# A change to a kernel

A Trainium2 kernel in raw Bass. Each change is traced through the code before it is run; then its result is given, and at the end why.

## The inputs

The reference program's inputs, by name, type and shape:

~~~text
L0_attn_x: float32 [8, 512, 128]
L0_attn_Wq: float32 [128, 128]
L0_attn_bq: float32 [128]
L0_attn_Wk: float32 [128, 128]
L0_attn_bk: float32 [128]
L0_attn_Wv: float32 [128, 128]
L0_attn_bv: float32 [128]
L0_attn_Wp: float32 [128, 128]
L0_attn_bp: float32 [128]
L0_attn_lambda_q1: float32 [8, 1, 8]
L0_attn_lambda_k1: float32 [8, 1, 8]
L0_attn_lambda_q2: float32 [8, 1, 8]
L0_attn_lambda_k2: float32 [8, 1, 8]
L0_ffn_router_weight: float32 [8, 128]
L0_ffn_ff_pre_act_weight: float32 [8, 512, 128]
L0_ffn_gate_weight: float32 [8, 512, 128]
L0_ffn_ff_post_act_weight: float32 [8, 128, 512]
L1_attn_W_K: float32 [16, 64, 128]
L1_attn_W_Q: float32 [16, 64, 128]
L1_attn_W_V: float32 [16, 64, 128]
L1_attn_W_O: float32 [128, 1024]
L1_ffn_router_w: float32 [128, 8]
L1_ffn_router_bias: float32 []
L1_ffn_gate_w: float32 [8, 128, 64]
L1_ffn_up_w: float32 [8, 128, 64]
L1_ffn_down_w: float32 [8, 64, 128]
L1_ffn_s_gate_w: float32 [128, 256]
L1_ffn_s_up_w: float32 [128, 256]
L1_ffn_s_down_w: float32 [256, 128]
~~~

## The kernel

This version passes the check below. Parts that the changes do not touch are left out, as marked.

~~~python
from collections import Counter
import numpy as np
import concourse.bass as bass
from concourse import mybir
from concourse.alu_op_type import AluOpType as ALU
F32 = mybir.dt.float32
F32R = mybir.dt.float32r
BF16 = mybir.dt.bfloat16
I32 = mybir.dt.int32
U32 = mybir.dt.uint32
ACT = mybir.ActivationFunctionType
AX = mybir.AxisListType
NB = 8
NT = 32
E = 8
# ... lines 16 to 42 left out
UNITS = [(b, r, qb) for b in range(NB) for r in range(8) for qb in (3, 0, 2, 1)]
NU = len(UNITS)
# ... lines 45 to 51 left out
    def wait_ge(self, sem, value):
        if value > self.seen.get(sem.name, 0):
            self.e.wait_ge(sem, value)
            self.seen[sem.name] = value
class Signal:
    def __init__(self, nc, name, marks, step=1):
        self.sem = nc.alloc_semaphore(name)
        self.marks = list(marks)
        self.value = {m: step * (i + 1) for i, m in enumerate(self.marks)}
        self.no = {m: i for i, m in enumerate(self.marks)}
        self.step = step
        self.n = 0
    def inc(self, *mark):
        assert self.marks[self.n] == mark, (self.sem.name, self.marks[self.n], mark)
        self.n += 1
        return self.sem, self.step
    def at(self, *mark):
        return self.sem, self.value[mark]
# ... lines 70 to 73 left out
    def inc(self):
        self.n += 1
        return self.sem, 1
    def last(self):
        return self.sem, self.n
class Load:
    def __init__(self, nc, name):
        self.sem = nc.alloc_semaphore(name)
        self.n = 0
    def inc(self):
        self.n += 1
        return self.sem, 16
    def at(self, n):
        return self.sem, 16 * n
def schedule():
# ... lines 89 to 94 left out
        if kind in "qk":
# ... lines 96 to 99 left out
    def add(kind, *key):
        units.append((kind, key))
        for k in EMPTIED.get(kind, ()):
            units.append((k, key))
# ... lines 104 to 138 left out
    def table(h):
        for kind in ("table", "spans", "lines", "rows_of"):
# ... lines 141 to 195 left out
        if at in (9, 13):
# ... lines 197 to 209 left out
    for n, more in enumerate(([("k", 1)], [("low", "k", 1)], [("v", 1), ("zero", 1)], [])):
# ... lines 211 to 287 left out
    def qk_weights():
# ... lines 289 to 381 left out
    add("outward", NP_ - 1)
# ... lines 383 to 386 left out
    def beside_round(k, b):
        if k == 2 and b > 0:
            add("op1", b - 1)
        if k == 5 and b + 1 < NB:
            add("turn1", b + 1)
        if k == 7 and b > 0:
# ... lines 393 to 398 stand in the diff
                add("v1", to, n // 2, n % 2)
    def after_round(k, b):
        if k == 2 and b + 1 < NB:
            add("ln", "c", b + 1)
        if k == 3 and b + 1 < NB:
            add("apply", "c", b + 1)
        if b > 0:
            if k == 5:
                add("ln", "d", b - 1)
            elif k == 6:
                add("apply", "d", b - 1)
            elif k == 11:
                add("likely", "d", b - 1)
            elif k == 12:
                add("bias", b - 1)
                add("top", "d", b - 1)
            elif k == 13:
# ... lines 416 to 423 stand in the diff
        yield
        add("apply", "d", NB - 1)
        yield
        add("rturn1", NB - 1)
        yield
        add("logits", "d", NB - 1)
        yield
        add("likely", "d", NB - 1)
        add("bias", NB - 1)
        add("top", "d", NB - 1)
# ... lines 434 to 441 stand in the diff
        b, k = x // 16, x % 16
        u, p, z = 2 * x, 2 * x - 2, (x - 3) // 2
        now, old = x < NU // 2, 0 <= p < NU
        if now:
            if k == 8 and b + 2 < NB:
                back = returned(b + 2)
            add("scores1", u)
            add("scores1", u + 1)
            add("soft", u)
            add("exp1", u, 0)
            r = 8 * b + k // 2 + 1
            if k % 2 == 0 and r < 8 * NB:
                add("heads", r // 8, r % 8, 0)
# ... lines 455 to 466 left out
        if x % 2 and 0 <= z < NU // 4:
            for kb in range(4):
                add("values", z, kb)
# ... lines 470 to 475 left out
        if old:
            add("turnp", p + 1, 0)
            add("turnp", p + 1, 1)
        if now:
            for _ in range(2):
# ... lines 481 to 497 stand in the diff
def program(nc, T, out):
    order = schedule()
    def of(*kinds):
        if len(kinds) == 1:
            return [key for kind, key in order if kind == kinds[0]]
        return [(kind, *key) for kind, key in order if kind in kinds]
    PE, DVE, ACTE, POOL, SP = (Engine(e) for e in (nc.tensor, nc.vector, nc.scalar, nc.gpsimd, nc.sync))
    V, S, G, M, Q = nc.vector, nc.scalar, nc.gpsimd, nc.tensor, nc.sync
    def sb(name, shape, dt=F32):
        return nc.alloc_sbuf_tensor(name, shape, dt)
    def dram(name, shape, dt=F32):
        return nc.dram_tensor(name, shape, dt, kind="Internal").ap()
    def whole(t):
        return t[tuple(slice(None) for _ in t.shape)]
    ar1 = sb("ar1", [128, 16384])
    ar2 = sb("ar2", [128, 8192])
# ... lines 514 to 518 left out
    ar1r, ar2r = all_r[:, 0:16384], all_r[:, 16384:24576]
# ... lines 520 to 522 left out
    identr = nc.alloc_sbuf_tensor("identr", [128, 128], F32R)
    identf = identr[:, :].bitcast(F32)
# ... lines 525 to 531 left out
    lam = sb("lam", [8, 4, 8])
# ... lines 533 to 535 left out
    xnT = [sb(f"xnT{i}", [128, 512]) for i in range(2)]
# ... lines 537 to 539 left out
    bank = [nc.alloc_psum_tensor(f"bank{i}", [128, 512], F32) for i in range(4)]
    pS = [nc.alloc_psum_tensor(f"pS{i}", [128, 1024], F32) for i in range(2)]
    misc = bank[3]
# ... lines 543 to 548 left out
    rd, rp, rsrt, rg, rq, rpx, rsel, rw, rpos, rf0, rf1 = (rr[:, n] for n in range(11))
# ... lines 550 to 569 left out
    gw1, uw1, dw1 = sb("gw1", [128, 768]), sb("uw1", [128, 768]), sb("dw1", [128, 6, 128])
    rt1, rb1 = sb("rt1", [128, E]), sb("rb1", [128, 1])
    nm1, den1, rd1 = (sb(n, [128, 8]) for n in ("nm1", "den1", "rd1"))
    xT4 = sb("xT4", [128, 4096])
# ... lines 574 to 600 left out
    sg = [ar1[:, 4096 + 256 * i:4352 + 256 * i] for i in range(4)]
    eo = [ar1[:, 5120 + 256 * i:5376 + 256 * i] for i in range(2)]
    wx_rows = T["wx"].rearrange("e p m f -> (e p) (m f)")
    row_bank = bank[2]
    pg = [pS[i // 2][:, 512 * (i % 2):512 * (i % 2) + 512] for i in range(4)]
    po = [bank[0], bank[1]]
    gat = [[ar2[:, 6656 + 256 * i + 128 * n:6784 + 256 * i + 128 * n] for n in range(2)] for i in range(NGR)]
    wqk = [res[:, :], oT[:, :]] + [att[i][:, :, :].rearrange("p t d -> p (t d)") for i in range(2)]
    zT = ar2[:, 0:4096].rearrange("p (r n) -> p r n", r=8)
    v1 = [ar1[:, 4096 * i:4096 * i + 4096].rearrange("p (k f) -> p k f", k=4) for i in range(2)]
    yT = [[ar1[:, 8192 + 1024 * i + 512 * a:8704 + 1024 * i + 512 * a] for a in range(2)] for i in range(2)]
    pr_, pr_r = ([a[:, 10240 + 512 * i:10752 + 512 * i] for i in range(7)] + [c[:, 7680:8192]]
                 for a, c in ((ar1, ar2), (ar1r, ar2r)))
# ... lines 614 to 622 stand in the diff
        return slice(4 * b, 4 * b + 4)
    def over(a, b):
        return a[:, B4(b), None].broadcast_to([128, 4, E])
    def flat(a, b):
        return a[:, B4(b), :].rearrange("p t e -> p (t e)")
    def every(a):
        return a[:, :, None].broadcast_to([128, E, NT])
# ... lines 630 to 637 stand in the diff
    for kind, key in order:
        if kind == "k" and key == (0,):
            continue
        if kind == "heads" and keys_apart(*key):
# ... lines 642 to 653 stand in the diff
    def misc_free(*use):
        if use not in misc_before:
            return s_full.sem, 0
        was = misc_before[use]
        if use[0] == "place" and was[0] == "shift":
            was = misc_before[was]
        return (s_mact if was in s_mact.value else s_mdve).at(*was)
    s_id = Signal(nc, "consts", [(n,) for n in ("zero_id", "ones", "half", "identf", "zrow", "mask0",
# ... lines 662 to 709 left out
    s_key = Signal(nc, "keys1", [k for k in of("heads") if keys_apart(*k)])
    s_key_taken = Signal(nc, "keys1_taken", s_key.marks)
    s_s1 = Signal(nc, "scores1", [(u, a) for (u,) in of("scores1") for a in range(2)])
    s_m1 = Signal(nc, "maxima1", s_s1.marks)
    s_e1 = Signal(nc, "exps1", s_s1.marks)
    s_r1 = Signal(nc, "recips1", of("norm"))
    s_p1 = Signal(nc, "probs1", [(u, a) for (u,) in of("norm") for a in range(2)])
    s_t1 = Signal(nc, "probs_turned", of("turnp"))
    s_ta = Signal(nc, "turned_by_act", [k for k in of("turnp") if k[1] == 0])
    s_td = Signal(nc, "turned_by_dve", [k for k in of("turnp") if k[1] == 1])
    s_v = Signal(nc, "values1", of("values"))
    s_z = Signal(nc, "z_taken", [k for k in of("values") if k[1] == 3])
    s_w1 = Signal(nc, "gates1", of("weigh1"))
# ... lines 723 to 734 stand in the diff
    a_dq, a_dk, a_dm, a_st, a_ones, a_ms, a_eo = (
        [Load(nc, f"a_{n}{i}") for i in range(2)] for n in ("dq", "dk", "dm", "st", "ones", "ms", "eo"))
    a_zero = [Load(nc, f"a_zero{b}") for b in range(NB)]
# ... lines 738 to 743 stand in the diff
        return a_sc[sc_ring(b)].at(8 if b == NB - 1 else 8 * (b // 2 + 1))
    def list_of(b):
        return int(b >= EARLY)
    def weights_col(p):
        h, w, n = PASSES[p]
        return n if w == 256 else PAIRS[h] + n
# ... lines 750 to 763 left out
    XN = {"p": "turn", "c": "turn1"}
    xn_users = [(XN[k[1]], k[2]) for k in of("apply", "scale") if k[1] in XN and (k[0] == "apply" or k[3] == 0)]
    def xn_free(stage, b):
        n = xn_users.index((XN[stage], b))
        return s_full.at(*xn_users[n - 1]) if n else (s_full.sem, 0)
    def low_done(what, b):
        return s_kfree.at(0) if (what, b) == ("k", 0) else s_mdve.at(what, b)
    def keys_done(b, r):
        return (s_key_taken if keys_apart(b, r, 1) else s_mdve).at(*((b, r, 1) if keys_apart(b, r, 1)
                                                                     else ("heads", b, r, 1)))
    def hidden_last(p):
        return s_hid.at(p, 3)
    def x_done(b, stage):
        if stage == "r":
            return s_mdve.at("op", b)
        if stage == "c":
            return s_comb.at(b, 3)
        return s_mdve.at("op1", b)
    def sync_program():
        def load(sem, dst, src):
            Q.dma_start(dst, src).then_inc(*sem.inc())
        def begin():
            load(a_x[0], x[:, 0:4, :], xin[:, 0:4, :])
            for dst, src in ((w0, "W0"), (bqk, "bqk"), (bvp, "bvp"), (lam, "lam")):
# ... lines 788 to 791 left out
        def late(n):
            if n == 0:
                SP.wait_ge(*stacked(0))
                SP.wait_ge(*stacked(1))
# ... lines 796 to 804 left out
        def qk_weights(a):
            if a == 0:
                SP.wait_ge(*low_done("k", NB - 1))
            elif a == 1:
                SP.wait_ge(*s_full.at("fin", NG - 1))
            else:
                SP.wait_ge(*s_full.at("at", NB - 4 + a))
            load(a_wqk, wqk[a], T["wqk1"][a])
        def q_rows(b):
            i = b % 2
            if b >= 2:
                SP.wait_ge(*stacked(4 * b - 5))
            SP.wait_ge(*s_hi.at("q", b))
            Q.dma_start(dq[i][:, 0:8, :], qkp[0][:, 0, :]).then_inc(*a_dq[i].inc())
            SP.wait_ge(*low_done("q", b))
            Q.dma_start(dq[i][:, 8:16, :], qkp[0][:, 1, :]).then_inc(*a_dq[i].inc())
        def k_rows(b):
# ... lines 822 to 824 left out
            if b >= 2:
                SP.wait_ge(*stacked(4 * b - 5))
            SP.wait_ge(*s_hi.at("k", b))
            for a in (0, 2):
                Q.dma_start(dk[i][:, 8 * a:8 * a + 8, :], qkp[1][:, 0, :]).then_inc(*a_dk[i].inc())
            SP.wait_ge(*low_done("k", b))
            Q.dma_start(dk[i][:, 8:16, :], qkp[1][:, 1, :]).then_inc(*a_dk[i].inc())
        def shift(Gr):
            i = Gr % 2
            SP.wait_ge(*s_mact.at("shift", Gr))
            if Gr >= 2:
                SP.wait_ge(*a_ms[i].at(2 * (Gr // 2)))
            Q.dma_start(dm[i], mT[i]).then_inc(*a_dm[i].inc())
        def clear(b, half):
            SP.wait_ge(*s_id.at("zrow"))
            h = list_of(b)
            at = 512 * (b - EARLY * h)
            rows = rows_in[h].rearrange("(e n) d -> e n d", e=E)[4 * half:4 * half + 4, at:at + 512, :]
            Q.dma_start(rows.rearrange("e (p r) d -> p e (r d)", p=128),
                        zrow[:, None, :].broadcast_to([128, 4, 512])).then_inc(*a_zero[b].inc())
        def outward(p):
            i, (h, w, n) = p % 2, PASSES[p]
            at = 128 * rows_col(p)
# ... lines 848 to 861 stand in the diff
        for b in range(NB):
            SP.wait_ge(*a_out[b].at(1))
    def tensor_program():
        def turned(src, use):
            PE.wait_ge(*misc_free(*use))
            PE.wait_ge(*s_id.at("identf"))
            for t, s in enumerate(src[:, 128 * t:128 * t + 128] for t in range(4)):
                ins = M.transpose(misc[:, 128 * t:128 * t + 128].bitcast(F32R), s, identr[:, :])
            ins.then_inc(*s_full.inc(*use))
        def turn(b):
            PE.wait_ge(*normed("p", b))
            turned(xn_r, ("turn", b))
        def q_rows(b):
            PE.wait_ge(*s_mact.at("turn", b))
            PE.wait_ge(*a_w0.at(4))
            PE.wait_ge(*misc_free("q", b))
            M.matmul(misc[:, :], w0[:, 0, :], xnT[b % 2][:, :], start=True, stop=True).then_inc(*s_full.inc("q", b))
        def k_rows(b):
            if b == 0:
                M.matmul(bank[0][:, :], w0[:, 1, :], xnT[0][:, :], start=True, stop=True).then_inc(*s_k0.inc(0))
                return
            PE.wait_ge(*misc_free("k", b))
            M.matmul(misc[:, :], w0[:, 1, :], xnT[b % 2][:, :], start=True, stop=True).then_inc(*s_full.inc("k", b))
        def v_rows(b):
            i = b % 2
            PE.wait_ge(*misc_free("v", b))
# ... lines 888 to 891 left out
        def lam_():
            PE.wait_ge(*s_nlv.at("dve"))
            PE.wait_ge(*s_id.at("ones"))
            PE.wait_ge(*misc_free("lam"))
            M.matmul(misc[:, 0:1], onesf[0:8, :], lamw[:, 23:24], start=True, stop=True).then_inc(*s_full.inc("lam"))
        def scores(Gr, c):
# ... lines 898 to 901 left out
            if n >= 3:
                PE.wait_ge(*s_mx.at(*s_mx.marks[n - 3]))
            M.matmul(bS[n % 3], qst[b % 2][rows, i, 128 * qb:128 * qb + 128], kst[b % 2][rows, i, :], start=True,
                     stop=True).then_inc(*s_sc.inc(Gr, c))
        def shift(Gr):
            i = Gr % 2
            PE.wait_ge(*s_mp.at(Gr))
            PE.wait_ge(*misc_free("shift", Gr))
            PE.wait_ge(*s_id.at("identf"))
            M.transpose(misc[0:32, 0:128].bitcast(F32R), mp[i][:, :, :].rearrange("p q c -> p (q c)").bitcast(F32R),
                        identr[:, :]).then_inc(*s_full.inc("shift", Gr))
        def exp_(Gr, kb, j):
# ... lines 914 to 917 left out
            if n >= 3:
                PE.wait_ge(*s_ex.at(*s_ex.marks[n - 3]))
# ... lines 920 to 923 left out
        def pv(Gr, kb, j):
            b, g = Gr // 4, Gr % 4
            PE.wait_ge(*s_mdve.at("v", b))
# ... lines 927 to 931 left out
        def fin(Gr):
            PE.wait_ge(*s_oT.at(Gr))
            turned(oT_r, ("fin", Gr))
        def at(b):
            PE.wait_ge(*s_diff.at(b))
            turned(att_r[b % 2], ("at", b))
        def op(b):
            PE.wait_ge(*s_mact.at("at", b))
            PE.wait_ge(*misc_free("op", b))
# ... lines 941 to 944 left out
        def rturn(b):
            PE.wait_ge(*normed("r", b))
            turned(xs_r[b % 2], ("rturn", b))
        def logits(stage, b):
            if stage == "r":
                PE.wait_ge(*s_mact.at("rturn", b))
                PE.wait_ge(*a_rt.at(1))
                xT, w = xsT[:, :], rt0
            else:
                PE.wait_ge(*s_mact.at("rturn1", b))
# ... lines 955 to 960 left out
        def place(b):
# ... lines 962 to 970 left out
        def table(h):
# ... lines 972 to 999 left out
        def outward(p):
# ... lines 1001 to 1012 left out
        def spread(what):
# ... lines 1014 to 1019 left out
            PE.wait_ge(*misc_free(*use))
            M.matmul(misc[:, 0:src.shape[-1]], onesf[:, :], src, start=True, stop=True).then_inc(*s_full.inc(*use))
        def tied():
            af = eq.rearrange("p e t -> p (e t)")
            PE.wait_ge(*s_tied.at("eq"))
            PE.wait_ge(*misc_free("tied"))
            M.matmul(misc[:, 0:256], ustrict[:, :], af, start=True, stop=True)
            M.matmul(misc[:, 256:512], onesf[:, :], af, start=True, stop=True).then_inc(*s_full.inc("tied"))
        def turn1(b):
            PE.wait_ge(*normed("c", b))
            turned(xn_r, ("turn1", b))
        def v1_(b, t, n):
            PE.wait_ge(*s_mact.at("turn1", b))
            PE.wait_ge(*a_w1.at(7))
            lhs, rhs = xnT[b % 2][:, 128 * t:128 * t + 128], wv1[:, 512 * n:512 * n + 512]
            if b == 0 and n:
# ... lines 1036 to 1039 left out
                M.matmul(bank[2][:, :], lhs, rhs, start=True, stop=True).then_inc(*s_b2.inc(b, t, n))
            else:
                PE.wait_ge(*misc_free("v1", b, t, n))
                M.matmul(misc[:, :], lhs, rhs, start=True, stop=True).then_inc(*s_full.inc("v1", b, t, n))
        def heads(b, r, a):
            PE.wait_ge(*s_mact.at("turn1", b))
# ... lines 1046 to 1055 left out
            PE.wait_ge(*misc_free("heads", b, r, a))
            M.matmul(misc[:, :], wqk[2 * a + r // 4][:, 128 * k:128 * k + 128], xnT[b % 2][:, :], start=True,
                     stop=True).then_inc(*s_full.inc("heads", b, r, a))
        def scores1(u):
            b, r, qb = UNITS[u]
            s, w, i = u % 2, 128 * (qb + 1), (8 * b + r) % 2
            if u % 4 == 0:
                PE.wait_ge(*s_mdve.at("heads", b, r, 0))
# ... lines 1064 to 1072 left out
        def turnp(u, a):
# ... lines 1074 to 1076 left out
            if u:
                PE.wait_ge(*(s_td if a else s_ta).at(u - 1, a))
# ... lines 1079 to 1085 left out
        def values(pair, kb):
            b, r, i = pair // 8, pair % 8, pair % 2
            PE.wait_ge(*s_ta.at(4 * pair + 3, 0))
            PE.wait_ge(*s_td.at(4 * pair + 3, 1))
            PE.wait_ge(*s_mdve.at("v1", b, 3, 0))
            if b:
                PE.wait_ge(*s_mact.at("v1", b, 3, 1))
# ... lines 1093 to 1098 left out
            for a in range(2):
                h = 2 * r + a
                w = pT4[i][:, 3 - kb, 128 * (kb + 1):640] if a else pT4[i][:, kb, 0:128 * (4 - kb)]
                ins = M.matmul(bank[2][64 * a:64 * a + 64, 128 * kb:512], v1[b % 2][:, kb, 64 * h:64 * h + 64], w,
                               start=(kb == 0), stop=(kb == 3))
            ins.then_inc(*s_v.inc(pair, kb))
        def op1(b):
            PE.wait_ge(*s_z.at(8 * b + 7, 3))
            PE.wait_ge(*misc_free("op1", b))
            for t in range(4):
                for r in range(8):
                    ins = M.matmul(misc[:, 128 * t:128 * t + 128], zT[:, r, 128 * t:128 * t + 128], wo1[:, r, :],
                                   start=(r == 0), stop=(r == 7))
            ins.then_inc(*s_full.inc("op1", b))
# ... lines 1113 to 1168 stand in the diff
    c_dve_lam = (nc.alloc_semaphore("lam_min"), 1)
    LN_SET = {"p": 0, "c": 0, "r": 1, "d": 1}
    def scalar_program():
        def turn(b):
            ACTE.wait_ge(*s_full.at("turn", b))
            if b >= 2:
                ACTE.wait_ge(*s_full.at("v", b - 2))
            S.copy(xnT[b % 2][:, :], misc[:, :]).then_inc(*s_mact.inc("turn", b))
        def q_rows(b):
# ... lines 1178 to 1180 left out
            S.activation(qkp[0][:, 0, :].bitcast(F32R), misc[:, :], ACT.Identity,
                         bias=bqk[:, 0:1]).then_inc(*s_hi.inc("q", b))
        def k_rows(b):
            if b == 0:
# ... lines 1185 to 1188 left out
                for a in (0, 2):
                    S.dma_start(dk[0][:, 8 * a:8 * a + 8, :], qkp[1][:, 0, :]).then_inc(*a_dk[0].inc())
                ACTE.wait_ge(*low_done("k", 0))
                S.dma_start(dk[0][:, 8:16, :], qkp[1][:, 1, :]).then_inc(*a_dk[0].inc())
# ... lines 1193 to 1212 left out
        def lam_():
            ACTE.wait_ge(*c_dve_lam)
            S.activation(lamw[:, 20:22], lamw[:, 18:20], ACT.Exp).then_inc(*s_lam.inc("act"))
        def zero(i):
            if i:
                ACTE.wait_ge(*s_id.at("zrow"))
                S.copy(ar1r[32:64, 8192:16384].rearrange("p (m n) -> p m n", n=512),
                       zrow[32:64, None, :].broadcast_to([32, 16, 512])).then_inc(*s_za.inc(0))
        def consts():
            ACTE.wait_ge(*s_id.at("zrow"))
            for h in range(2):
                S.dma_start(rows_out[h][ROWS[h]:ROWS[h] + 1, :], zrow[0:1, 0:128]).then_inc(*a_zr.inc())
        def shift(Gr):
            i = Gr % 2
            ACTE.wait_ge(*s_full.at("shift", Gr))
            if Gr >= 2:
                ACTE.wait_ge(*a_dm[i].at(Gr // 2))
            S.copy(mT[i], misc[0:32, 0:128]).then_inc(*s_mact.inc("shift", Gr))
        def exp_(Gr, kb, j):
            n = s_st.no[Gr, kb, j]
            ACTE.wait_ge(*s_st.at(Gr, kb, j))
            S.activation(pt[n % NPT], bST[n % 3], ACT.Exp, scale=QK_SCALE).then_inc(*s_ex.inc(Gr, kb, j))
        def take(Gr):
            ACTE.wait_ge(*s_pv.at(Gr, 3, 3))
            if Gr:
                ACTE.wait_ge(*s_full.at("fin", Gr - 1))
            S.copy(oT[:, :], bO[:, :]).then_inc(*s_oT.inc(Gr))
        def at(b):
            ACTE.wait_ge(*s_full.at("at", b))
            if b:
                ACTE.wait_ge(*s_full.at("op", b - 1))
            S.copy(aT[:, :], misc[:, :]).then_inc(*s_mact.inc("at", b))
        def rturn(b):
            ACTE.wait_ge(*s_full.at("rturn", b))
            if b:
                ACTE.wait_ge(*s_full.at("logits", "r", b - 1))
            S.copy(xsT[:, :], misc[:, :]).then_inc(*s_mact.inc("rturn", b))
        def logits(stage, b):
            ACTE.wait_ge(*s_mdve.at("logits", stage, b))
            S.activation(rd[:, B4(b), :], rd[:, B4(b), :], ACT.Exp).then_inc(*s_lexp.inc(stage, b))
        def place(b):
            ACTE.wait_ge(*s_full.at("place", b))
            S.copy(flat(rpos, b), misc[:, 128:160]).then_inc(*s_mact.inc("place", b))
        def xturn(p):
# ... lines 1257 to 1260 left out
            S.copy(xeT[p % 2][:, 0:w], row_bank[:, 0:w]).then_inc(*s_xeT.inc(p))
        def hidden(p, f):
            w = PASSES[p][1]
            ACTE.wait_ge(*s_hid.at(p, f))
            S.activation(sg[f][:, 0:w], pg[f][:, 256:256 + w], ACT.Silu).then_inc(*s_silu.inc(p, f))
        def outward(p):
# ... lines 1267 to 1270 left out
            S.copy(eo[i][:, 0:w], po[i][:, 0:w]).then_inc(*s_eo.inc(p))
        def turn1(b):
            ACTE.wait_ge(*s_full.at("turn1", b))
# ... lines 1274 to 1278 left out
            S.copy(xnT[b % 2][:, :], misc[:, :]).then_inc(*s_mact.inc("turn1", b))
        def v1_(b, t, n):
# ... lines 1281 to 1283 left out
            if b >= 2:
                ACTE.wait_ge(*s_v.at(8 * (b - 1) - 1, 3))
# ... lines 1286 to 1289 left out
            if b == 0:
                ACTE.wait_ge(*s_b2.at(0, t, 1))
                S.copy(o, bank[2][:, :]).then_inc(*s_b2_taken.inc(0, t, 1))
            else:
                ACTE.wait_ge(*s_full.at("v1", b, t, n))
                S.copy(o, misc[:, :]).then_inc(*s_mact.inc("v1", b, t, n))
        def heads(b, r, a):
# ... lines 1297 to 1301 left out
            S.copy(yT[n % 2][1], bank[2][:, :]).then_inc(*s_key_taken.inc(b, r, 1))
        def warm_():
            S.activation(warm[:, 2:3], warm[:, 0:1], ACT.Exp)
        def exp1(u, a):
# ... lines 1306 to 1310 left out
        def turnp(u, a):
# ... lines 1312 to 1316 left out
            S.copy(o[:, :, 0:128],
                   tbank[0][:, 0:w].rearrange("p (t n) -> p t n", n=128)).then_inc(*s_ta.inc(u, 0))
        def values(pair, kb):
            if kb < 3:
                return
            ACTE.wait_ge(*s_v.at(pair, 3))
            S.copy(zT[:, pair % 8, :], bank[2][:, :]).then_inc(*s_z.inc(pair, 3))
# ... lines 1324 to 1356 stand in the diff
    def vector_program():
        def after():
            DVE.wait_ge(*c_dve.last())
        ln_before = {}
        for sets in ("pc", "rd"):
            those = [k for k in lns if k[0] in sets]
# ... lines 1363 to 1384 left out
        def apply(stage, b):
# ... lines 1386 to 1394 left out
            else:
                dst = xs[0]
                if b:
                    DVE.wait_ge(*s_full.at("rturn1", b - 1))
# ... lines 1399 to 1404 left out
        def ones_of_v():
            for i in range(2):
                V.memset(ar2[:, 2048 * i:2048 * i + 2048], 0.0).then_inc(*c_dve.inc())
                after()
                V.memset(vst[i][:, :, :, 8:9], 1.0).then_inc(*s_v1s.inc(i))
        def low_part(what, b, src):
# ... lines 1411 to 1414 left out
            ins.then_inc(*(s_kfree.inc(0) if (what, b) == ("k", 0) else s_mdve.inc(what, b)))
        def low(what, b):
            low_part(what, b, bank[0] if (what, b) == ("k", 0) else misc)
        def v_rows(b):
# ... lines 1419 to 1423 left out
            V.tensor_tensor(vst[i][:, :, :, 0:8], misc[:, :].rearrange("p (t h d) -> p t h d", t=4, h=16),
                            bvp[:, 0, :].rearrange("p (h d) -> p h d", d=8)[:, None, :, :]
                            .broadcast_to([128, 4, 16, 8]), ALU.add).then_inc(*s_mdve.inc("v", b))
        def lam_():
# ... lines 1428 to 1440 left out
            DVE.wait_ge(*s_full.at("lam"))
            V.tensor_copy(nlv[:, :], misc[:, 0:1]).then_inc(*s_mdve.inc("lam"))
# ... lines 1443 to 1459 left out
        def fin(Gr):
# ... lines 1461 to 1481 left out
        def logits(stage, b):
# ... lines 1483 to 1515 left out
        def place(b):
# ... lines 1517 to 1533 left out
        def table(h):
# ... lines 1535 to 1539 left out
            V.tensor_copy(n_all, misc[:, 0:8]).then_inc(*s_mdve.inc("table", h))
# ... lines 1541 to 1646 left out
        tau, cnt, hit = (rs8[:, 8 * n:8 * n + 8] for n in range(3))
# ... lines 1648 to 1688 left out
            V.tensor_reduce(cnt, eg, AX.X, ALU.add).then_inc(*s_try.inc("more"))
        def more():
            DVE.wait_ge(*s_full.at("more"))
            V.tensor_copy(hit, misc[:, 0:8]).then_inc(*s_mdve.inc("more"))
        def tied():
# ... lines 1694 to 1710 left out
        def back(n):
# ... lines 1712 to 1714 left out
            V.tensor_tensor(rq, f, rw, ALU.mult).then_inc(*c_dve.inc())
# ... lines 1716 to 1743 left out
        def v1_(b, t, n):
# ... lines 1745 to 1747 left out
            if b >= 2:
                DVE.wait_ge(*s_v.at(8 * (b - 1) - 1, 3))
# ... lines 1750 to 1753 left out
            V.tensor_copy(v1[b % 2][:, t, 0:512], misc[:, :]).then_inc(*s_mdve.inc("v1", b, t, 0))
        def heads(b, r, a):
# ... lines 1756 to 1758 left out
            DVE.wait_ge(*s_full.at("heads", b, r, a))
            if n >= 2:
                DVE.wait_ge(*s_s1.at(4 * (n - 2) + 3, 1))
            V.tensor_copy(yT[n % 2][a], misc[:, :]).then_inc(*s_mdve.inc("heads", b, r, a))
        def soft(u):
            w = 128 * (UNITS[u][2] + 1)
            DVE.wait_ge(*s_id.at("mask"))
# ... lines 1766 to 1771 left out
        def norm(u):
# ... lines 1773 to 1777 left out
        def turnp(u, a):
# ... lines 1779 to 1782 left out
            V.tensor_copy(pT4[i][:, 3 - qb:4, w:w + 128],
                          tbank[1][:, 0:w].rearrange("p (t n) -> p t n", n=128)).then_inc(*s_td.inc(u, 1))
        def op1(b):
            xt = x[:, B4(b), :]
            DVE.wait_ge(*s_full.at("op1", b))
            V.tensor_tensor(xt, misc[:, :].rearrange("p (t d) -> p t d", t=4), xt,
                            ALU.add).then_inc(*s_mdve.inc("op1", b))
        def weigh1(b):
            B = B4(b)
            DVE.wait_ge(*s_sel.at("d", b))
            V.tensor_tensor(rq[:, B, :], rp[:, B, :], rsel[:, B, :], ALU.mult).then_inc(*c_dve.inc())
            after()
            V.tensor_reduce(r32[0][:, B], rq[:, B, :], AX.X, ALU.add).then_inc(*c_dve.inc())
            after()
            V.tensor_scalar(r32[1][:, B], r32[0][:, B], 1e-20, None, ALU.add).then_inc(*c_dve.inc())
            after()
# ... lines 1799 to 1816 stand in the diff
                "bias": bias, "top": top, "chosen": chosen, "place_": place, "rows_at": rows_at, "table_": table,
# ... lines 1818 to 1824 stand in the diff
    def pool_program():
        def after():
            POOL.wait_ge(*c_pool.last())
        def begin():
            G.memset(identf[:, :], 0.0).then_inc(*s_id.inc("zero_id"))
            G.memset(onesf[:, :], 1.0).then_inc(*s_id.inc("ones"))
            G.memset(mhalf[:, :], -0.5).then_inc(*s_id.inc("half"))
            POOL.wait_ge(*s_id.at("zero_id"))
            G.affine_select(out=identr[:, :], in_=identr[:, :], compare_op=ALU.not_equal, fill=1.0, base=0,
                            pattern=[[-1, 128]], channel_multiplier=1).then_inc(*s_id.inc("identf"))
# ... lines 1835 to 1844 left out
        def zero(i):
            if i == 0:
                POOL.wait_ge(*s_id.at("identf"))
                G.memset(zero_rows(0, 1), 0.0).then_inc(*s_zp.inc(0))
                ones(0)
                G.memset(zrow[:, :], 0.0).then_inc(*s_id.inc("zrow"))
        def consts():
            G.memset(maskf[:, :], 0.0).then_inc(*s_id.inc("mask0"))
            POOL.wait_ge(*s_id.at("mask0"))
            G.affine_select(out=maskf[:, 384:512], in_=maskf[:, 384:512], compare_op=ALU.is_ge, fill=NEG, base=0,
                            pattern=[[-1, 128]], channel_multiplier=1).then_inc(*s_id.inc("mask"))
            G.affine_select(out=ustrict[:, :], in_=onesf[:, :], compare_op=ALU.is_gt, fill=0.0, base=0,
                            pattern=[[1, 128]], channel_multiplier=-1).then_inc(*s_id.inc("ustrict"))
            G.memset(warm[:, :], 0.0).then_inc(*s_id.inc("warm"))
            POOL.wait_ge(*s_id.at("warm"))
            G.memset(zero_rows(1, 1), 0.0).then_inc(*s_zp.inc(1))
            POOL.wait_ge(*s_zp.at(1))
        def ln(stage, b):
            mv, ve, rstd, nm = ln_sets[LN_SET[stage]][1:5]
            POOL.wait_ge(*s_var.at(stage, b))
            POOL.wait_ge(*s_id.at("half"))
            G.tensor_scalar(ve[:, :], mv[:, :, 1], LN_EPS, None, ALU.add).then_inc(*c_pool.inc())
# ... lines 1867 to 1870 left out
            if by_act:
                after()
                G.tensor_tensor(ve[:, :], mv[:, :, 0], rstd[:, :], ALU.mult).then_inc(*c_pool.inc())
                after()
                G.tensor_scalar(nm[:, :], ve[:, :], -1.0, None, ALU.mult).then_inc(*s_rstd.inc(stage, b))
# ... lines 1876 to 1883 left out
        def stack(b, m):
# ... lines 1885 to 1902 left out
            heads = src.bitcast(F32R).rearrange("(i a) c n -> a c i n", a=2)
            G.dma_start(dst[64 * a + 16 * n:64 * a + 16 * n + rows, pairs, :],
                        heads[a][of_:of_ + rows, pairs, :]).then_inc(*sem.inc())
        def parts(Gr):
# ... lines 1907 to 1909 left out
            if Gr >= 2:
                POOL.wait_ge(*s_full.at("shift", Gr - 2))
            G.tensor_copy(mp[i][:, :, 0:4].bitcast(F32R), mv_).then_inc(*c_pool.inc())
# ... lines 1913 to 1915 left out
        def land(Gr):
# ... lines 1917 to 1920 left out
            heads = dm[i].bitcast(F32R).rearrange("(q c i a) n -> a c i q n", q=4, c=2, a=2)
            for a in range(2):
                G.dma_start(qst[b % 2][64 * a + 32:64 * a + 34, 2 * g:2 * g + 2, :]
                            .rearrange("c i (q n) -> c i q n", q=4), heads[a]).then_inc(*a_ms[i].inc())
        def chosen(stage, b):
            B, K = B4(b), (2 if stage == "r" else 4)
            POOL.wait_ge(*s_eq.at(stage, b))
            G.tensor_tensor(rpx[:, B, :], rpx[:, B, :], over(r32[3], b), ALU.add).then_inc(*c_pool.inc())
            after()
            G.tensor_scalar(rpx[:, B, :], rpx[:, B, :], K + 0.5, None, ALU.is_lt).then_inc(*c_pool.inc())
            after()
            G.tensor_tensor(rq[:, B, :], rpx[:, B, :], rq[:, B, :], ALU.mult).then_inc(*c_pool.inc())
            after()
            G.tensor_tensor(rsel[:, B, :], rg[:, B, :], rq[:, B, :], ALU.add).then_inc(*s_sel.inc(stage, b))
# ... lines 1935 to 1944 left out
        def place(b):
# ... lines 1946 to 1948 left out
            POOL.wait_ge(*s_mact.at("place", b))
# ... lines 1950 to 1953 left out
            G.tensor_tensor(rg[:, B, :], rf0[:, B, :], rd[:, B, :], ALU.mult).then_inc(*s_pick.inc(b, 0))
            G.tensor_tensor(rq[:, B, :], rf1[:, B, :], rd[:, B, :], ALU.mult).then_inc(*s_pick.inc(b, 1))
# ... lines 1956 to 1996 left out
        def fetch(b, t, n):
# ... lines 1998 to 2010 left out
            G.indirect_dma_start(
                gat[t][n], None, rows_out[h],
                bass.IndirectOffsetOnAxis(ap=idx[n][:, 4 * b + t:4 * b + t + 1],
                                          axis=0)).then_inc(*a_ga[t].inc())
        def norm(u):
            w, c = 128 * (UNITS[u][2] + 1), 2 * (u % 4)
            POOL.wait_ge(*s_r1.at(u))
# ... lines 2018 to 2034 stand in the diff
    sync_program()
    tensor_program()
    scalar_program()
    vector_program()
    pool_program()
def layout(inputs):
# ... lines 2041 to 2046 left out
    r["bvp"] = c(np.broadcast_to(np.stack([f["L0_attn_bv"], f["L0_attn_bp"]])[None], (128, 2, 128)))
# ... lines 2048 to 2085 left out
~~~

## The check

Each version is built for the chip and then run in the instruction-level simulator with its race detector on. The run must end, and the outputs must be finite and agree with the reference within bounds. A version can fail by a data race, a semaphore race, a deadlock, NaN or inf, wrong values, a read of memory that it has not written, or a refusal by the build. The simulator fills memory that was never written with NaN and refuses most reads of bytes that still belong to an earlier tile.

## Change 1, to the kernel above

~~~diff
--- before.py
+++ after.py
@@ -393,6 +393,8 @@
             add("rturn1", b - 1)
         if k == 9 and b > 0:
             add("logits", "d", b - 1)
+        if k == 11 and b > 1:
+            add("gturn", b - 2)
         for late, to in ((0, b + 1), (16, b)):
             if k + late in V1_AT and 0 < to < NB:
                 n = V1_AT.index(k + late)
@@ -416,8 +418,9 @@
                 add("chosen", "d", b - 1)
         if k == 4 and b > 1:
             add("weigh1", b - 2)
+        if b == NB - 1 and k in (12, 13):
+            add("gates_in", k - 12)
     def last_route():
-        add("weigh1", NB - 2)
         add("op1", NB - 1)
         yield
         add("ln", "d", NB - 1)
@@ -434,8 +437,11 @@
         yield
         add("chosen", "d", NB - 1)
         yield
-        add("weigh1", NB - 1)
-        yield
+        for b in (NB - 2, NB - 1):
+            add("weigh1", b)
+            yield
+            add("gturn", b)
+            yield
     V1_AT = (6, 8, 10, 12, 13, 14, 15, 16)
     back = returned(1)
     for x in range(NU // 2 + 5):
@@ -481,17 +487,16 @@
                 next(back, None)
             after_round(k, b)
     proj = last_route()
-    for t in range(NT + 2):
-        if t < NT:
-            add("gate", t)
-        if 0 <= t - 2 < NT:
-            add("down", t - 2)
-        if t < NT:
-            add("gate2", t)
-        next(proj, None)
-        if 0 <= t - 1 < NT:
-            add("turn4", t - 1)
-        if t == 26:
+    for b in range(NB + 1):
+        for c in range(6):
+            if b < NB:
+                add("gate", b, c)
+                next(proj, None)
+                if c == 4 and b >= 1 and b + 1 < NB:
+                    add("gates_in", b + 1)
+            if b > 0 and c in (2, 3, 4, 5):
+                add("down", 4 * b - 6 + c)
+        if b == NB - 3:
             for x in proj:
                 pass
     return units
@@ -614,9 +619,12 @@
     pT = [ar1[:, 13824:16384], ar2[:, 4096:6656]]
     pT4 = [t.rearrange("p (k n) -> p k n", k=4) for t in pT]
     tbank = [bank[0], bank[1]]
-    sr = [ar1[:, 768 * i:768 * i + 768] for i in range(2)]
-    aa, aa_r = ([a[:, 2048 + 768 * i:2816 + 768 * i] for i in range(2)] for a in (ar1, ar1r))
-    aaT = [ar1[:, 4096 + 768 * i:4864 + 768 * i].rearrange("p (c n) -> p c n", c=6) for i in range(2)]
+    gw = [ar1[:, 2048 * i:2048 * i + 2048].rearrange("p (c n) -> p c n", c=4) for i in range(2)]
+    aa = [ar1[:, 8192 + 3072 * i:11264 + 3072 * i].rearrange("p (c n) -> p c n", c=6) for i in range(2)]
+    sr = [ar2[:, 6656:7168], ar2[:, 7168:7680], xnT[0][:, :]]
+    gu = [[pS[i][:, 512 * a:512 * a + 512] for a in range(2)] for i in range(2)] + [[bank[i][:, :] for i in range(2)]]
+    gT = [sb(f"gT{i}", [32, 128]) for i in range(2)]
+    gd = [dram(f"gd{b}", [E, 512]) for b in range(NB)]
     xin = T["x"].rearrange("(t p) d -> p t d", p=128)
     oview = out.rearrange("(t p) d -> p t d", p=128)
     def B4(b):
@@ -630,8 +638,8 @@
     def by_expert(a):
         return a.rearrange("p t e -> p e t")
     c_pe, c_dve, c_act, c_pool = (Chain(nc, n) for n in ("own_pe", "own_dve", "own_act", "own_pool"))
-    BY_ACT = ("turn", "shift", "at", "rturn", "place", "turn1", "rturn1")
-    BY_DVE = ("q", "k", "v", "lam", "fin", "op", "logits", "table", "hit", "more", "tied", "heads", "op1", "down")
+    BY_ACT = ("turn", "shift", "at", "rturn", "place", "turn1", "rturn1", "gturn")
+    BY_DVE = ("q", "k", "v", "lam", "fin", "op", "logits", "table", "hit", "more", "tied", "heads", "op1")
     def keys_apart(b, r, a):
         return a == 1 and 8 * b + r >= 2
     misc_uses = []
@@ -642,12 +650,10 @@
             continue
         if kind == "v1" and (key[2] == 0 or key[0] > 0):
             misc_uses.append(("v1", *key))
-        elif kind == "turn4":
-            misc_uses.append(("turn4", *key))
         elif kind in BY_ACT or kind in BY_DVE:
             misc_uses.append((kind, *key))
     s_full = Signal(nc, "misc_full", misc_uses)
-    s_mact = Signal(nc, "misc_by_act", [m for m in misc_uses if m[0] in BY_ACT or m[0] == "turn4"
+    s_mact = Signal(nc, "misc_by_act", [m for m in misc_uses if m[0] in BY_ACT
                                         or (m[0] == "v1" and m[3] == 1)])
     s_mdve = Signal(nc, "misc_by_dve", [m for m in misc_uses if m[0] in BY_DVE or (m[0] == "v1" and m[3] == 0)])
     misc_before = dict(zip(misc_uses[1:], misc_uses))
@@ -723,12 +729,9 @@
     s_g = Signal(nc, "gate_up", of("gate"))
     s_gs = Signal(nc, "gate_silu", of("gate"))
     s_gm = Signal(nc, "gate_times", of("gate"))
-    s_g2 = Signal(nc, "gate_up2", of("gate2"))
-    s_gs2 = Signal(nc, "gate_silu2", of("gate2"))
-    s_gm2 = Signal(nc, "gate_times2", of("gate2"))
-    s_aw = Signal(nc, "gate_weighed", of("gate2"))
-    s_t4 = Signal(nc, "gate_turned", of("turn4"))
-    s_t4a = Signal(nc, "gate_turned_taken", of("turn4"))
+    s_aw = Signal(nc, "gate_weighed", [k for k in of("gate") if k[1] < 4])
+    s_down = Signal(nc, "down", of("down"))
+    s_y = Signal(nc, "down_added", of("down"))
     a_x = [Load(nc, f"a_x{b}") for b in range(NB)]
     a_w0, a_rt, a_cst, a_w1, a_wqk, a_zr = (Load(nc, f"a_{n}") for n in ("w0", "rt", "cst", "w1", "wqk", "zr"))
     a_zq, a_st0 = Load(nc, "a_zq"), Load(nc, "a_st_first")
@@ -738,6 +741,8 @@
     a_sc = [Load(nc, f"a_sc{i}") for i in range(3)]
     a_wx, a_xe, a_ga = ([Load(nc, f"a_{n}{i}") for i in range(NWS)] for n in ("wx", "xe", "ga"))
     a_out = [Load(nc, f"a_out{b}") for b in range(NB)]
+    a_gd = [Load(nc, f"a_gd{b}") for b in range(NB)]
+    a_gw = [Load(nc, f"a_gw{i}") for i in range(2)]
     def sc_ring(b):
         return 2 if b == NB - 1 else b % 2
     def scattered(b):
@@ -848,14 +853,29 @@
             SP.wait_ge(*s_eo.at(p))
             Q.dma_start(rows_out[h][at:at + w, :].rearrange("(t p) d -> p t d", p=128),
                         eo[i][:, 0:w].rearrange("p (t d) -> p t d", d=128)).then_inc(*a_eo[i].inc())
+        def gates_out(b):
+            SP.wait_ge(*s_mact.at("gturn", b))
+            Q.dma_start(gd[b].rearrange("e (t n) -> t e n", t=4), gT[b % 2][:, :]).then_inc(*a_gd[b].inc())
+        def gates_in(b):
+            i = b % 2
+            SP.wait_ge(*a_gd[b].at(1))
+            if b < 2:
+                SP.wait_ge(*s_v.at(8 * (NB - 1) - 1, 3))
+            else:
+                SP.wait_ge(*s_aw.at(b - 2, 3))
+            experts = gd[b].rearrange("(c a) n -> a c n", a=2)
+            for a in range(2):
+                Q.dma_start(gw[i][64 * a:64 * a + 64, :, :],
+                            experts[a][None, :, :].broadcast_to([64, 4, 512])).then_inc(*a_gw[i].inc())
         def down(t):
             if t % 4 == 3:
                 b = t // 4
-                SP.wait_ge(*s_mdve.at("down", t))
+                SP.wait_ge(*s_y.at(t))
                 Q.dma_start(oview[:, B4(b), :], x[:, B4(b), :]).then_inc(*a_out[b].inc())
         begin()
         mine = {"late": late, "q": q_rows, "k": k_rows, "shift_": shift, "clear": clear,
-                "outward": outward, "wqk": qk_weights, "down": down}
+                "outward": outward, "wqk": qk_weights, "gturn": gates_out,
+                "gates_in": gates_in, "down": down}
         for kind, key in order:
             if kind in mine:
                 mine[kind](*key)
@@ -1113,56 +1133,42 @@
         def rturn1(b):
             PE.wait_ge(*normed("d", b))
             turned(xs_r[0], ("rturn1", b))
-        def gate(t):
-            i = t % 2
-            xt = xT4[:, 128 * t:128 * t + 128]
-            PE.wait_ge(*s_mact.at("rturn1", t // 4))
-            if t >= 2:
-                PE.wait_ge(*s_gm.at(t - 2))
-            else:
+        def gturn(b):
+            PE.wait_ge(*s_w1.at(b))
+            PE.wait_ge(*misc_free("gturn", b))
+            PE.wait_ge(*s_id.at("identf"))
+            M.transpose(misc[0:32, 0:128], flat(rw, b), identf).then_inc(*s_full.inc("gturn", b))
+        def gate(b, c):
+            n = 6 * b + c
+            i = n % 3
+            xt = xT4[:, 512 * b:512 * b + 512]
+            PE.wait_ge(*s_mact.at("rturn1", b))
+            if n >= 3:
+                PE.wait_ge(*s_gm.at(*s_gm.marks[n - 3]))
+            elif i < 2:
                 PE.wait_ge(*s_m1.at(NU - 2 + i, 1))
-            M.matmul(pS[i][:, 0:512], xt, gw1[:, 0:512], start=True, stop=True)
-            M.matmul(pS[i][:, 512:1024], xt, uw1[:, 0:512], start=True, stop=True).then_inc(*s_g.inc(t))
-        def gate2(t):
-            i = t % 2
-            xt = xT4[:, 128 * t:128 * t + 128]
-            if t >= 2:
-                PE.wait_ge(*s_gm2.at(t - 2))
-            else:
-                PE.wait_ge(*(s_td if i else s_ta).at(NU - 1, i))
-            M.matmul(bank[i][:, 0:256], xt, gw1[:, 512:768], start=True, stop=True)
-            M.matmul(bank[i][:, 256:512], xt, uw1[:, 512:768], start=True, stop=True).then_inc(*s_g2.inc(t))
-        def turn4(t):
-            i = t % 2
-            PE.wait_ge(*s_aw.at(t))
-            PE.wait_ge(*s_gm2.at(t))
-            if t:
-                PE.wait_ge(*s_t4a.at(t - 1))
+            else:
+                PE.wait_ge(*s_ta.at(NU - 1, 0))
+                PE.wait_ge(*s_td.at(NU - 1, 1))
+            M.matmul(gu[i][0], gw1[:, 128 * c:128 * c + 128], xt, start=True, stop=True)
+            M.matmul(gu[i][1], uw1[:, 128 * c:128 * c + 128], xt, start=True, stop=True).then_inc(*s_g.inc(b, c))
+        def down(t):
+            b, at = t // 4, 128 * (t % 4)
+            if t >= 4:
+                PE.wait_ge(*s_y.at(t - 4))
             else:
                 PE.wait_ge(*s_z.at(63, 3))
-            for c in range(4):
-                ins = M.transpose(bank[2][:, 128 * c:128 * c + 128].bitcast(F32R), aa_r[i][:, 128 * c:128 * c + 128],
-                                  identr[:, :])
-            ins.then_inc(*s_t4.inc(t))
-            PE.wait_ge(*misc_free("turn4", t))
-            for c in range(2):
-                ins = M.transpose(misc[:, 128 * c:128 * c + 128].bitcast(F32R),
-                                  aa_r[i][:, 512 + 128 * c:640 + 128 * c], identr[:, :])
-            ins.then_inc(*s_full.inc("turn4", t))
-        def down(t):
-            i = t % 2
-            PE.wait_ge(*s_t4a.at(t))
-            PE.wait_ge(*s_mact.at("turn4", t))
-            PE.wait_ge(*misc_free("down", t))
             for c in range(6):
-                ins = M.matmul(misc[:, 256:384], aaT[i][:, c, :], dw1[:, c, :], start=(c == 0), stop=(c == 5))
-            ins.then_inc(*s_full.inc("down", t))
+                PE.wait_ge(*(s_aw if c < 4 else s_gm).at(b, c))
+                ins = M.matmul(bank[2][:, at:at + 128], aa[b % 2][:, c, at:at + 128], dw1[:, c, :], start=(c == 0),
+                               stop=(c == 5))
+            ins.then_inc(*s_down.inc(t))
         mine = {"turn": turn, "q": q_rows, "k": k_rows, "v": v_rows, "lam": lam_, "scores": scores, "shift": shift,
                 "exp": exp_, "pv": pv, "fin": fin, "at": at, "op": op, "rturn": rturn, "logits": logits,
                 "place": place, "table": table, "xturn": xturn, "hidden": hidden, "outward": outward,
                 "spread": spread, "tied": tied, "turn1": turn1, "v1": v1_, "heads": heads,
-                "scores1": scores1, "turnp": turnp, "values": values, "op1": op1, "rturn1": rturn1, "gate": gate,
-                "gate2": gate2, "turn4": turn4, "down": down}
+                "scores1": scores1, "turnp": turnp, "values": values, "op1": op1, "rturn1": rturn1, "gturn": gturn,
+                "gate": gate, "down": down}
         for kind, key in order:
             if kind in mine:
                 mine[kind](*key)
@@ -1324,33 +1330,22 @@
         def rturn1(b):
             ACTE.wait_ge(*s_full.at("rturn1", b))
             S.copy(xT4[:, 512 * b:512 * b + 512], misc[:, :]).then_inc(*s_mact.inc("rturn1", b))
-        def gate(t):
-            i = t % 2
-            ACTE.wait_ge(*s_g.at(t))
-            if t >= 2:
-                ACTE.wait_ge(*s_gm2.at(t - 2))
-            else:
-                ACTE.wait_ge(*s_v.at(63, 3))
-            S.activation(sr[i][:, 0:512], pS[i][:, 0:512], ACT.Silu).then_inc(*s_gs.inc(t))
-        def gate2(t):
-            i = t % 2
-            ACTE.wait_ge(*s_g2.at(t))
-            S.activation(sr[i][:, 512:768], bank[i][:, 0:256], ACT.Silu).then_inc(*s_gs2.inc(t))
-        def turn4(t):
-            i = t % 2
-            ACTE.wait_ge(*s_t4.at(t))
-            if t >= 2:
-                ACTE.wait_ge(*s_full.at("down", t - 2))
-            S.copy(aaT[i][:, 0:4, :],
-                   bank[2][:, :].rearrange("p (c n) -> p c n", c=4)).then_inc(*s_t4a.inc(t))
-            ACTE.wait_ge(*s_full.at("turn4", t))
-            S.copy(aaT[i][:, 4:6, :],
-                   misc[:, 0:256].rearrange("p (c n) -> p c n", c=2)).then_inc(*s_mact.inc("turn4", t))
+        def gturn(b):
+            ACTE.wait_ge(*s_full.at("gturn", b))
+            if b >= 2:
+                ACTE.wait_ge(*a_gd[b - 2].at(1))
+            S.copy(gT[b % 2][:, :], misc[0:32, 0:128]).then_inc(*s_mact.inc("gturn", b))
+        def gate(b, c):
+            n = 6 * b + c
+            ACTE.wait_ge(*s_g.at(b, c))
+            if n >= 3:
+                ACTE.wait_ge(*s_gm.at(*s_gm.marks[n - 3]))
+            S.activation(sr[n % 3], gu[n % 3][0], ACT.Silu).then_inc(*s_gs.inc(b, c))
         mine = {"turn_": turn, "q": q_rows, "k": k_rows, "scale": scale, "lam": lam_, "zero": zero, "consts": consts,
                 "shift_": shift, "exp": exp_, "take": take, "at_": at, "rturn_": rturn, "lexp": logits, "place_": place,
                 "xturn": xturn, "hidden": hidden, "outward": outward, "turn1": turn1, "v1": v1_, "heads": heads, "warm": warm_,
-                "exp1": exp1, "turnp": turnp, "values": values, "rturn1": rturn1, "gate": gate,
-                "gate2": gate2, "turn4": turn4}
+                "exp1": exp1, "turnp": turnp, "values": values, "rturn1": rturn1, "gturn": gturn,
+                "gate": gate}
         for kind, key in order:
             if kind in mine:
                 mine[kind](*key)
@@ -1799,18 +1794,16 @@
             V.reciprocal(r32[2][:, B], r32[1][:, B]).then_inc(*c_dve.inc())
             after()
             V.tensor_tensor(rw[:, B, :], rq[:, B, :], over(r32[2], b), ALU.mult).then_inc(*s_w1.inc(b))
-        def gate2(t):
-            i = t % 2
-            DVE.wait_ge(*s_gs.at(t))
-            if t >= 2:
-                DVE.wait_ge(*s_full.at("turn4", t - 2))
-            V.tensor_tensor(aa[i][:, 0:512], pS[i][:, 512:1024], sr[i][:, 0:512], ALU.mult).then_inc(*s_gm.inc(t))
-            DVE.wait_ge(*s_gs2.at(t))
-            V.tensor_tensor(aa[i][:, 512:768], bank[i][:, 256:512], sr[i][:, 512:768],
-                            ALU.mult).then_inc(*s_gm2.inc(t))
+        def gate(b, c):
+            n = 6 * b + c
+            DVE.wait_ge(*s_gs.at(b, c))
+            if b >= 2:
+                DVE.wait_ge(*s_down.at(4 * b - 5))
+            V.tensor_tensor(aa[b % 2][:, c, :], gu[n % 3][1], sr[n % 3], ALU.mult).then_inc(*s_gm.inc(b, c))
         def down(t):
-            DVE.wait_ge(*s_full.at("down", t))
-            V.tensor_tensor(x[:, t, :], misc[:, 256:384], x[:, t, :], ALU.add).then_inc(*s_mdve.inc("down", t))
+            at = 128 * (t % 4)
+            DVE.wait_ge(*s_down.at(t))
+            V.tensor_tensor(x[:, t, :], bank[2][:, at:at + 128], x[:, t, :], ALU.add).then_inc(*s_y.inc(t))
         mine = {"ln": ln, "ln2": ln2, "apply": apply, "ones_of_v": ones_of_v, "low": low,
                 "v_": v_rows, "lam": lam_, "zero": zero, "consts": consts,
                 "scores": scores, "fin_": fin, "diff": diff, "op_": op, "logits_": logits, "likely": likely,
@@ -1818,7 +1811,7 @@
                 "spans": spans, "lines": lines, "rows_of": rows_of, "locate": locate, "hidden": hidden, "weigh": weigh, "try": try_, "count": count,
                 "hit": hit_, "over": over_, "more": more, "tied": tied, "keep": keep, "back": back, "share": share, "combine": combine,
                 "v1": v1_, "heads": heads, "soft": soft, "norm": norm, "turnp": turnp, "op1": op1,
-                "weigh1": weigh1, "gate2": gate2, "down": down}
+                "weigh1": weigh1, "gate": gate, "down": down}
         for kind, key in order:
             if kind in mine:
                 mine[kind](*key)
@@ -2018,17 +2011,18 @@
             for a in range(2):
                 p = pr_[(2 * u + a) % NP][:, 0:w]
                 G.tensor_scalar(p, p, rd1[:, c + a:c + a + 1], 1.0, ALU.mult, ALU.mult).then_inc(*s_p1.inc(u, a))
-        def gate2(t):
-            POOL.wait_ge(*s_gm.at(t))
-            POOL.wait_ge(*s_w1.at(t // 4))
-            av = aa[t % 2][:, 0:512].rearrange("p (e n) -> p e n", e=E)
-            G.tensor_tensor(av, av, rw[:, t, :][:, :, None].broadcast_to([128, E, 64]),
-                            ALU.mult).then_inc(*s_aw.inc(t))
+        def gate(b, c):
+            if c >= 4:
+                return
+            POOL.wait_ge(*a_gw[b % 2].at(2 * (b // 2 + 1)))
+            POOL.wait_ge(*s_gm.at(b, c))
+            G.tensor_tensor(aa[b % 2][:, c, :], aa[b % 2][:, c, :], gw[b % 2][:, c, :],
+                            ALU.mult).then_inc(*s_aw.inc(b, c))
         begin()
         mine = {"ln_": ln, "ln2": ln2, "bias_x": bias_x, "zero": zero, "consts": consts, "ones": ones, "stack": stack, "parts": parts,
                 "land": land, "choose": chosen, "ahead": ahead,
                 "pick": place, "number": rows_at, "scatter": scatter, "rows": rows, "weights": weights,
-                "fetch": fetch, "norm": norm, "gate2": gate2}
+                "fetch": fetch, "norm": norm, "gate": gate}
         for kind, key in order:
             if kind in mine:
                 mine[kind](*key)
~~~

### Trace

1. The diff in order.
   - Schedule: `gturn(b-2)` at k==11; `gates_in(0/1)` at k 12/13 of block 7; `weigh1(6)` moves to the end of `last_route`; the tail becomes 8 blocks of 6 gates, with `down` one block late.
   - Buffers: `gw` = ar1 0:4096, `aa` = ar1 8192:14336, `sr` = ar2 6656:7680 plus xnT[0], `gu` = pS halves and banks 0/1, new `gT`, new DRAM `gd`.
   - Misc lists: `gturn` joins the ACT users; `turn4` and `down` leave.
   - Semaphores: `s_gs2`, `s_gm2`, `s_t4` go; `s_down`, `s_y`, `a_gd`, `a_gw` come.
   - SP gets `gates_out` and `gates_in`; PE, ACT, DVE and Pool gate bodies are rewritten; `down` uses bank[2].

2. Schedule counts. `weigh1` runs for 0..5 in the rounds and for 6, 7 in `last_route`. `gturn` runs for 0..5 and then 6, 7, each after its `weigh1`. `gates_in` covers 0, 1, then b+1 for b=1..6, so 2..7. `down` index 4b-6+c with c=2..5 gives 0..3 at b=1 and 28..31 at b=8. The proj generator yields fewer than 36 times and is flushed after b=5, so `rturn1(7)` and `gturn(7)` precede gate 7 and `gates_in(7)`.

3. Gate weights and layout. `M.transpose(misc[0:32, 0:128], flat(rw, b), identf)` takes [128,32] fp32 to [32,128], row 8t+e. `gates_out` writes it to `gd[b]` as "t e n", the same element order. `experts[a]` is [4,512] with expert 2c+a; it fills partitions 64a..64a+63 of `gw[i][:, c, :]`. Hidden chunk c holds rows 128c..128c+127, and experts are 64 wide, so partitions 0..63 are expert 2c. Token column 128t+n matches the xT4 columns. Chunks 4 and 5 stay unweighted, as columns 512:768 did. The values agree.

4. Is `gT` or `gd` reused early? ACT waits `s_full.at("gturn", b)` and, from b=2, `a_gd[b - 2].at(1)`. SP waits `s_mact` before reading `gT`, and `a_gd[b].at(1)` before loading `gd[b]`. The full 16 means landed, as the Trainium skill's DMA page says. Each `gd` is its own tensor. Closed.

5. `gw` over v1[0] (ar1 0:4096). Block 7 uses v1[1], 4096:8192. The last reader of v1[0] is pair 55; `s_v.at(8 * (NB - 1) - 1, 3)` is (55,3), waited on for b<2. For b=2, `s_aw.at(0, 3)` covers Pool's last read. `a_gw[0]` values: Pool wants 32 for b=0, 64 for b=2, 128 for b=6; each set of two DMAs is issued only after the preceding set was consumed, so no later increment fills an earlier wait.

6. `aa` over yT, pr_ and pT[0]. Gate (0,0) and (0,1) write 8192:9216, which is yT[0]; its last readers were scores of pair 62, whose maxima DVE itself took. Gates (0,2), (0,3) write yT[1]; PE gate n=2 first waits `s_ta.at(NU - 1, 0)` and `s_td.at(NU - 1, 1)`, after all scores. Gates (0,4) on write pr_; the same wait covers the last turns. Gate (1,5) writes 13824:14336, the start of pT[0]; PE `down(0)`, issued after gate (1,2), has waited `s_z.at(63, 3)`, so all `values` are over before gate (1,5). The removed ACT wait on `s_v.at(63, 3)` protected v1[0], which `sr` no longer covers.

7. `sr`. ar2 6656:7680 was `gat`, between pT[1] (ends 6656) and pr_ (7680); `gat` feeds layer 0's combine, long before. xnT[0] last held block 6; its `heads` matmuls feed scores finished earlier. From n=3 ACT waits `s_gm` of n-3, so DVE has read the slot. Closed.

8. `gu`. n=0,1 wait for `s_m1.at(NU - 2 + i, 1)`, the same wait on the same pS as the block removed. n=2 waits for both turned copies, freeing banks 0 and 1. From n=3 the wait on `s_gm` implies `s_gs`, so both readers are done. Each half is one bank with N=512. Legal.

9. `aa` reuse and cycles. DVE gate at b=2 waits `s_down.at(3)`, at b=7 `s_down.at(23)`, both issued in the preceding loop on PE. PE `down(4)` waits for `s_aw(1,0..3)` and `s_gm(1,4..5)`, and `s_y.at(0)`. Gate (2,2) precedes it and needs only `s_gm(1,5)`. Pool (2,0) needs `gates_in(2)`, issued in loop 1 after `s_aw(0,3)`. No cycle appears. The in-place Pool product touches only SBUF.

10. bank[2]: does `down(t+1)` meet DVE's read of `down(t)`? PE writes columns 128(t%4); the only guard is `s_y.at(t - 4)`. At b=8 no gates lie between: `down(28)` to `down(31)` run back to back, and DVE reads columns 0:128 while PE may write 128:256. The bytes are disjoint. The Trainium skill's PSUM page calls a TensorE write and a VectorE read in one bank and quadrant a collision even at disjoint columns, so on silicon this is a hazard. Whether the checker orders by bytes or by bank is not settled by the page. The kernel's printed code does contain `if use[0] == "place" and was[0] == "shift": was = misc_before[was]`, which lets `place` write misc beside ACT's read of `misc[0:32, 0:128]`; unless a left-out line of `place` waits, that is the same pattern in the version that passes.

11. Accumulation in bank[2]. Each `down` opens with start at c==0 and closes at c==5 before the next begins, on PE in order. The clearing of the bank's written bits therefore hits only finished groups, whose data stays.

12. The remaining output. SP `down` waits `s_y.at(t)` at t%4==3 and stores the block; DVE adds complete in order. SBUF growth is `gT`, 1 KiB per partition.

13. Forecast. Values, buffer lifetimes and semaphore counts close. The riskiest new access is bank[2]'s four column slices under `s_y.at(t - 4)`; same-byte reuse is closed by that line, while bank sharing stays a residual risk of a bank conflict. The `place`/`shift` exemption points towards a check that goes by bytes, so a pass is the likelier outcome.

Verdict before the run: it passes the check (chance of passing: 64 in 100).

### Result

The version failed with a data race.

~~~text
PsumBankConflict: PSUM bank conflict (core 0): DVE READ(bank2) and the earlier PE WRITE(bank2) both use PSUM bank 2, partitions 0-31, and nothing orders them: the earlier instruction is PE instruction #5586 and engine DVE is only synchronized with PE instructions through #5578.
Prior Instruction I-9328 :  PE Matmult out=[dt.float32@bank2_set+128:[[512, 128], [1, 128]]] in=[dt.float32@dw1_set+640:[[768, 128], [1, 128]], dt.float32@ar1_set+10880:[[16384, 128], [1, 128]]] start_tensor_calc=False stop_tensor_calc=True tile_size=(128, 128) tile_position=(0, 0)  update:S[down]++1
Current Instruction I-19520 : DVE TensorTensor wait:S[down]>=1 out=[dt.float32@x_set:[[4096, 128], [1, 128]]] in=[dt.float32@bank2_set:[[512, 128], [1, 128]], dt.float32@x_set:[[4096, 128], [1, 128]]] op=AluOpType.add  update:S[down_added]++1
~~~

## Trying a fix

Step 10 found this fault: PE's `down(1)` writes `bank2_set+128` while DVE's `down(0)`, released by `S[down]>=1`, reads columns 0:128. PE #5586 is past DVE's #5578. The guard `s_y.at(t - 4)` protects bytes only; each next group must wait for the preceding addition.

~~~diff
--- before.py
+++ after.py
@@ -1155,6 +1155,6 @@
         def down(t):
             b, at = t // 4, 128 * (t % 4)
-            if t >= 4:
-                PE.wait_ge(*s_y.at(t - 4))
+            if t:
+                PE.wait_ge(*s_y.at(t - 1))
             else:
                 PE.wait_ge(*s_z.at(63, 3))
~~~

PE now starts `down(t)` only after DVE has added `down(t - 1)`, while DVE already waits for the current group, so the two alternate on bank[2]. The first group keeps `s_z.at(63, 3)`. DVE's preceding addition needs only work placed earlier in the schedule, gates and a `down` of PE among it, so no cycle appears. No space or count changes. A later fault hidden by this early stop is the remaining risk. Chance of passing: 88 in 100.

The patched version passed the check.

The run confirms that `s_y.at(t - 1)` closes the reported conflict in the simulator, with no deadlock or later fault; the patched version was not run on a chip. It cures the fault and keeps the four column slices. The overlap that it takes away, of a group's writes with the preceding addition, is the one that the rule forbids.

## Why change 1 failed

The deciding rule is that accesses by two engines to one PSUM bank and quadrant must be ordered, even where their columns are disjoint. It stands in the Trainium skill's PSUM page: guard by bank and quadrant, not by address.

Before the change, `down` wrote `misc[:, 256:384]`, and the next `turn4` waited `misc_free("turn4", t)`. Where no other use of misc came between, that stood for DVE's read of the preceding `down`.

A chip would be exposed to harm when the two overlap: the page measured a collision error even at disjoint columns, and wrong data in most colliding reads. Not run on a chip.

The trace in hindsight. Step 10 reached the fault and then set it aside. It called the cited page unsettled for the checker ("not settled by the page") and leaned on the `place`/`shift` exemption, while admitting that a left-out line of `place` might wait. Step 13 then made that inference decide the forecast. The patched version passes a check that refuses unordered use of one bank, so a left-out line or other order likely separates those two accesses.

Step 10 also looked only at b=8, where "no gates lie between"; the message shows the first pair, where one gate lies between and gives no ordering. Of DVE's work, gate (1,3) waits only for `s_gm` of (1,0), which comes before the addition of `down(0)`. Step 10 also called `s_y.at(t - 4)` "the only guard", which holds only from t = 4: `down(1)` took the other branch, `s_z.at(63, 3)`, which orders nothing against that addition either.

Better evidence stood in the diff's removed lines. The waits of the old `down` prove little, since it also needed the `aaT` that the ACT copy writes. The wait of `turn4` on misc tells more: its columns `misc[:, 0:256]` are disjoint from those of `down`, and the passing kernel ordered the two all the same. The change moved `down` to bank 2 without such an order.

The lifetime of `gw` in step 5 and the reuse of `aa` between blocks in step 9 hold on the printed lines.

To carry over. When a change packs successive matmul outputs into column slices of one PSUM bank, check that each PE write is ordered, directly or through other waits, against every access by another engine to that bank and quadrant, not only against those to the same columns.
